# A change to a kernel

A Trainium2 kernel in raw Bass. Each change is traced through the code before it is run; then its result is given, and at the end why.

## The inputs

From the reference program:

~~~python
kernel_name = 'mk_macaron_d1_jaxref_r8_69a2a2'
_drawn_inputs = setup_inputs
def setup_inputs(seed: int=0):
    np.random.seed(seed)
    _w = jnp.asarray
    def _L0_attn_setup():
        import jax, jax.numpy as jnp
        import numpy as np
        COSINE_SIM_SCALE = 8.0
        LN_EPS = 1e-05
        HEADS = 8
        def _l2norm(t, eps=1e-12):
            return t * jax.lax.rsqrt(jnp.sum(t * t, axis=-1, keepdims=True) + eps)
        key = jax.random.key(seed)
        k1, k2, k3 = jax.random.split(key, 3)
        b, n, dim = (2, 256, 128)
        inner = 64
        return {'x': jax.random.normal(k1, (b, n, dim), dtype=jnp.float32), 'ln_w': jnp.ones((dim,), dtype=jnp.float32), 'ln_b': jnp.zeros((dim,), dtype=jnp.float32), 'w_qkv': jax.random.normal(k2, (dim, 3 * inner), dtype=jnp.float32) * 0.02, 'w_out': jax.random.normal(k3, (inner, dim), dtype=jnp.float32) * 0.02}
    _L0_attn_in = _L0_attn_setup()
    def _L0_ffn_setup():
        import jax, jax.numpy as jnp
        import numpy as np
        TEMPERATURE = 0.5
        CAPACITY_FACTOR = 1.25
        TOP_K = 1
        key = jax.random.key(seed)
        ks = jax.random.split(key, 5)
        B, S, D, H, E = (4, 256, 128, 256, 8)
        s = 0.02
        return {'x': jax.random.normal(ks[0], (B, S, D), jnp.float32), 'gate_w': jax.random.normal(ks[1], (E, D), jnp.float32) * s, 'gate_b': jnp.zeros((E,), jnp.float32), 'rms_w': jnp.ones((E,), jnp.float32), 'w1': jax.random.normal(ks[2], (E, D, H), jnp.float32) * s, 'b1': jnp.zeros((E, H), jnp.float32), 'w2': jax.random.normal(ks[3], (E, H, D), jnp.float32) * s, 'b2': jnp.zeros((E, D), jnp.float32)}
    _L0_ffn_in = _L0_ffn_setup()
    _d = {'L0_attn_x': _L0_attn_in['x'], 'L0_attn_ln_w': _L0_attn_in['ln_w'], 'L0_attn_ln_b': _L0_attn_in['ln_b'], 'L0_attn_w_qkv': _L0_attn_in['w_qkv'], 'L0_attn_w_out': _L0_attn_in['w_out'], 'L0_ffn_gate_w': _L0_ffn_in['gate_w'], 'L0_ffn_gate_b': _L0_ffn_in['gate_b'], 'L0_ffn_rms_w': _L0_ffn_in['rms_w'], 'L0_ffn_w1': _L0_ffn_in['w1'], 'L0_ffn_b1': _L0_ffn_in['b1'], 'L0_ffn_w2': _L0_ffn_in['w2'], 'L0_ffn_b2': _L0_ffn_in['b2']}
    _x0 = _d['L0_attn_x']
    _d['L0_attn_x'] = jax.random.normal(jax.random.fold_in(jax.random.key(seed), 1), (2, 1024, 128), dtype=_x0.dtype)
    del _x0
    return _d
def setup_inputs(seed=0):
    import zlib
    import numpy as np
    out = dict(_drawn_inputs(seed))
    spreads = {'L0_attn_ln_w': (1.0, 0.6),
     'L0_attn_ln_b': (0.0, 0.8),
     'L0_ffn_gate_b': (0.0, 0.8),
     'L0_ffn_rms_w': (1.0, 0.6),
     'L0_ffn_b1': (0.0, 0.1),
     'L0_ffn_b2': (0.0, 0.1)}
    factors = {'L0_attn_w_qkv': 4.813, 'L0_attn_w_out': 4.617, 'L0_ffn_gate_w': 8.0}
    for name, (base, spread) in spreads.items():
        noise = np.random.default_rng([zlib.crc32(name.encode()), seed]).standard_normal(out[name].shape)
        drawn = base * np.exp(spread * noise) if base else spread * noise
        out[name] = jnp.asarray(drawn.astype(out[name].dtype))
    for name, factor in factors.items():
        out[name] = (out[name] * factor).astype(out[name].dtype)
    return out
~~~

## The kernel

This version passes the check below. Parts that the changes do not touch are left out, as marked.

~~~python
from contextlib import ExitStack
import concourse.bass as bass
import numpy as np
from concourse import mybir
from concourse.alu_op_type import AluOpType as ALU
P = 128
BATCH, SEQ, DIM = 2, 1024, 128
TOKENS = BATCH * SEQ
TILES = TOKENS // P
GROUP_TILES = 4
GROUP = GROUP_TILES * P
GROUPS = TOKENS // GROUP
# ... lines 13 to 22 left out
QUADS = 2
ROW = 32
HALF = P // 2
SPREAD = ROW // QUADS
BLOCKS = GROUP // ROW
SCALE = 8.0
# ... lines 29 to 31 left out
S_SETS = 3
CORNER_SLOTS = 4
P_SLOTS = 8
PV_LAG = 3
PV_CLOSER = 35
FFN, ATT = 0, 1
Q_GROUPS = SEQ // GROUP
TURNS = 2 * (GROUPS - 1)
LAST = GROUPS - 1
# ... lines 41 to 65 left out
def score_items(q_group):
    full = [[(kt, 0, GROUP, 0)] for kt in range(GROUP_TILES * q_group)]
    d = GROUP_TILES * q_group
    later = [[(d, 64, 448, 0), (d + 3, 448, 64, 448)], [(d + 1, 192, 320, 0), (d + 2, 320, 192, 320)]]
    corners = [(d + i, P * i, HALF, HALF * (i // 2)) for i in range(GROUP_TILES)]
    return full + later + [corners]
def build(nc, x, ln_w, ln_b, w_qkv, w_out, gate_w, gate_b, rms_w, w1, b1, w2, b2, out):
# ... lines 73 to 79 left out
    with ctx:
        def sb(name, shape, dt=f32):
            return ctx.enter_context(nc.sbuf_tensor(name, shape, dt))
        def sem(name):
            return ctx.enter_context(nc.semaphore(name))
# ... lines 85 to 136 left out
        probs = sb("probs", [P, P_SLOTS, 2, GROUP])
# ... lines 138 to 142 left out
        turned_dram = [nc.dram_tensor(f"turned{n}", (P, GROUP), f32, kind="Internal").ap() for n in range(TURNS)]
        ps = ctx.enter_context(nc.psum_tensor("ps", [P, 8, GROUP], f32))
        x_in = [sem(f"x_in{g}") for g in range(GROUPS)]
        small_in, b2_in, rows_in, wqkv_in, wout_in = (sem(n) for n in ("small_in", "b2_in", "rows_in", "wqkv_in", "wout_in"))
        w1_in = [sem(f"w1_in{k}") for k in range(WEIGHT_PARTS)]
        w2_in = [sem(f"w2_in{k}") for k in range(WEIGHT_PARTS)]
        out_stored = sem("out_stored")
        const_self, const_ready = sem("const_self"), sem("const_ready")
        small_t, cols_ready = sem("small_t"), sem("cols_ready")
        first_half_t, first_half_hi = sem("first_half_t"), sem("first_half_hi")
        x_in_first, var_first, rstd_first = sem("x_in_first"), sem("var_first"), sem("rstd_first")
        w1_hi_ready, w1_ready = sem("w1_hi_ready"), sem("w1_ready")
        w2_hi_ready, w2_ready = sem("w2_hi_ready"), sem("w2_ready")
        bn_done, mv_done, var_done, rstd_done, xn_done, ln_t, xf_done = (
            [sem(f"{n}_{kind}") for kind in ("ffn", "att")]
            for n in ("bn_done", "mv_done", "var_done", "rstd_done", "xn_done", "ln_t", "xf_done"))
        hi_done, xT_ready = sem("hi_done"), sem("xT_ready")
        gate_mm, gate_logits_done, gate_self, gate_rms_done, gate_shifted, gate_tanh_done, gate_ready = (
            sem(n) for n in ("gate_mm", "gate_logits_done", "gate_self", "gate_rms_done", "gate_shifted", "gate_tanh_done",
                             "gate_ready"))
        up_done, gelu_done, h_hi_done, split_done, down_done = (
            sem(n) for n in ("up_done", "gelu_done", "h_hi_done", "split_done", "down_done"))
        cols_zero = sem("cols_zero")
        y_evac, y_t, resid = sem("y_evac"), sem("y_t"), sem("resid")
        qkv_mm, qkv_copied, sq_done, seed_done, newton_done, qkn_done, hi16_done, stack_done = (
            sem(n) for n in ("qkv_mm", "qkv_copied", "sq_done", "seed_done", "newton_done", "qkn_done", "hi16_done",
                             "stack_done"))
        stacks_in = [sem(f"stacks_in{p}") for p in range(GROUPS)]
        scores_done, exp_done, mask_done, pv_done = (sem(n) for n in ("scores_done", "exp_done", "mask_done", "pv_done"))
        v_zero = sem("v_zero")
        third_mm, third_copied = sem("third_mm"), sem("third_copied")
        corners_zero = sem("corners_zero")
        corners_in = [sem(f"corners_in{p}") for p in range(GROUPS)]
        o_copied, rden_done, o_scaled_done, o_ready = sem("o_copied"), sem("rden_done"), sem("o_scaled_done"), sem("o_ready")
        o_zero = sem("o_zero")
        job_filled, job_emptied = sem("job_filled"), sem("job_emptied")
        turned, bounced, early_hi = sem("turned"), sem("bounced"), sem("early_hi")
        features_in = {F: sem(f"features_in{F}") for F in range(GROUPS + 1, 2 * GROUPS)}
        y_in = {F: sem(f"y_in{F}") for F in range(GROUPS, 2 * GROUPS - 1)}
        units = [(b, qg, quad) for b in range(BATCH) for qg in range(Q_GROUPS) for quad in range(QUADS)]
        steps = []
        for u, (b, qg, quad) in enumerate(units):
            items = score_items(qg)
            for k, item in enumerate(items):
                for pair in range(2):
                    steps.append(dict(unit=u, b=b, qg=qg, quad=quad, pair=pair, item=item, first=(k == 0),
                                      last=(k == len(items) - 1), local=k, corners=(k == len(items) - 1),
                                      diagonal=any(kt >= GROUP_TILES * qg for kt, *_ in item)))
        masks_until, n_masks = [], 0
        for st in steps:
            n_masks += 2 if st["diagonal"] else 0
            masks_until.append(n_masks)
        quad_steps = len(steps) // 2
        quads_until_unit = [max(i for i, st in enumerate(steps) if st["unit"] == u) // 2 + 1 for u in range(len(units))]
        last_quad = [n - 1 for n in quads_until_unit]
        halves = ((0, 1), (2, 3))
        SEED_OPS = 4
        pairs = len(units) // QUADS
        first_of_pair = [0] + [quads_until_unit[QUADS * i - 1] for i in range(1, pairs)]
        q1, q2, q3 = first_of_pair[1:]
        jobs = [(q1, "ln", LAST), (q1 + 2, "project", (0, 0)), (q1 + 4, "project", (0, 1)),
                (q1 + 5, "qkv", 0), (q1 + 7, "qkv", 1), (q2 + 3, "ffn_ln", 0),
                (q2 + 5, "project", (1, 0)), (q3, "project", (1, 1)),
                (q3 + 2, "project", (2, 0)), (q3 + 4, "project", (2, 1)),
                (quad_steps, "project", (pairs - 1, None))]
        assert len({at for at, *_ in jobs}) == len(jobs)
        job_number = {(kind, arg): n for n, (_, kind, arg) in enumerate(jobs)}
        gate_at = {q2 + 4: GROUPS, quad_steps - 3: GROUPS + 1}
        LATER_GATES = {0: GROUPS + 1, 2: GROUPS + 2, 3: GROUPS + 3}
        TANH_AT = 62
        def gate_of(layer, g):
# ... lines 214 to 223 stand in the diff
            at = jobs[n][0]
            return 13 - output_bank(steps[2 * min(at, quad_steps - 1)]["unit"] // QUADS)
        def pair_of_job(n):
            return steps[2 * min(jobs[n][0], quad_steps - 1)]["unit"] // QUADS
        by_dma = [("features", F) for F in range(GROUPS + 1, 2 * GROUPS)] + [("y", F) for F in range(GROUPS, 2 * GROUPS - 1)]
        turn_number = {what: n for n, what in enumerate(by_dma)}
        ALL_LANDED = 16 * P // ROW
        EARLY = GROUPS, GROUPS + 1
        def landing_slot(n):
            return w_raw[:, GROUP * n:GROUP * n + GROUP]
        def features(F):
            return xf[:, FFN, :] if F <= GROUPS else landing_slot(F - GROUPS - 1)
        def y_rows(F):
            return landing_slot(F - 1)
        def hi_until(F):
            return F + 1 if F < GROUPS else F + 1 - len(EARLY)
        def makes_features(F):
            return F + 1 if F < LAST else F + 2 if F in EARLY else None
        def pv_until(k):
            return k + 1 - (PV_LAG if k < PV_CLOSER else PV_LAG - 1)
        def v_part(quad):
            return slice(SPREAD * quad, SPREAD * quad + HEAD_DIM)
        def v_of(tiles, quad):
            return v_ones[:, tiles, 4 * quad:4 * quad + 4, v_part(quad)]
        def vector_rounds(layer, c, F):
            ends = isinstance(F, int) and F == 2 * GROUPS - 1 and c == CHUNKS - 1
            return c in VECTOR_ROUNDS[layer] and not ends
        def rounded_until(layer, F, c):
            first, second = (len(chunks) for chunks in VECTOR_ROUNDS)
            here = sum(i <= c for i in VECTOR_ROUNDS[layer])
            return first * F + here if layer == 0 else second * F + (first - second) * GROUPS + here
        def ffn_groups(eng, layer, group):
            for g in range(GROUPS):
                group(g)
        def schedule(layer, g):
            if layer == 1:
# ... lines 260 to 266 stand in the diff
        def corner_probs():
            return w_raw[:, V_CORNERS:].rearrange("p (s n h q) -> p s n h q", s=CORNER_SLOTS, n=GROUP_TILES, h=2)
        def corner_slot(unit, pair):
            return (2 * unit + pair) % CORNER_SLOTS
        def v_columns(qkv, quad):
            at = 2 * INNER + INNER // QUADS * quad
            return qkv[:, :, at:at + INNER // QUADS].rearrange("p t (h d) -> p t h d", h=4)
        def zero_fill(eng, tiles, done):
            eng.memset(v_ones[:, tiles, 0:4, HEAD_DIM + 1:ROW], 0.0).then_inc(done, 1)
            eng.memset(v_ones[:, tiles, 4:8, 0:SPREAD], 0.0).then_inc(done, 1)
            eng.memset(v_ones[:, tiles, 4:8, SPREAD + HEAD_DIM + 1:ROW], 0.0).then_inc(done, 1)
        def qkv_banks(p):
            return (BANK_KT, BANK_QT) if p == LAST - 1 else (BANK_QT, BANK_KT)
        def stack_words(stack):
            return stack[:, :, :].rearrange("p h r -> p (h r)").bitcast(f32)
        def newton_steps(p):
            return 3 if p >= LAST - 1 else 4
        def newton_until(p):
            return 3 * sum(newton_steps(i) for i in range(p + 1))
        def inverse_lengths(eng, p, rounds=range(3)):
            eng.wait_ge(seed_done, SEED_OPS * p + SEED_OPS)
            for step in rounds:
                done = newton_until(p - 1) + newton_steps(p) * step
                if done:
                    eng.wait_ge(newton_done, done)
                eng.tensor_tensor(newton[:, :], rnorm[:, :], rnorm[:, :], ALU.mult).then_inc(newton_done, 1)
                eng.wait_ge(newton_done, done + 1)
                eng.tensor_tensor(newton[:, :], newton[:, :], ss[:, :], ALU.mult).then_inc(newton_done, 1)
# ... lines 295 to 334 left out
        def _(sp):
# ... lines 336 to 367 left out
            def bounce(what, dst, done):
# ... lines 369 to 372 left out
                rows = turned_dram[n].rearrange("(u v) (i w z) -> w v i u z", v=ROW, w=P // ROW, z=ROW)
                for w in range(P // ROW):
                    sp.dma_start(dst[ROW * w:ROW * w + ROW, :].rearrange("p (i u z) -> p i u z", i=GROUP_TILES, z=ROW),
                                 rows[w]).then_inc(done, 16)
# ... lines 377 to 380 left out
            for parity, rows in enumerate((bottoms, tops)):
                unused = corner_probs()[rows, :, :, parity, :].rearrange("p s n q -> p (s n) q")
                nothing = o_scaled[rows, 0:2, :].rearrange("p b r -> p (b r)").unsqueeze(1)
                sp.dma_start(unused, nothing.to_broadcast([HALF, CORNER_SLOTS * GROUP_TILES, HALF])).then_inc(corners_zero, 16)
            v_by_parity = v_ones[:, :, :, :].rearrange("p (a b) h r -> p b a (h r)", b=2)
            for p in range(GROUPS):
# ... lines 387 to 390 left out
                for parity, rows in enumerate((tops, bottoms)):
                    sp.dma_start(v_corners()[rows, 2 * p:2 * p + 2, :, :].rearrange("p a h r -> p a (h r)"),
# ... lines 393 to 408 left out
        def _(pe):
            def ln_transpose(kind, n, others):
# ... lines 411 to 413 left out
                for i in range(GROUP_TILES):
                    m = pe.transpose(ps[:, BANK_LN, P * i:P * i + P], xn[:, kind, i, :], ident[:, :])
                m.then_inc(ln_t[kind], 1)
            def first_transposes(half, done):
                for i in halves[half]:
                    pe.wait_ge(xn_done[FFN], i + 1)
                    m = pe.transpose(ps[:, FIRST_BANKS[half], P * i:P * i + P], xn[:, FFN, i, :], ident[:, :])
                m.then_inc(done, 1)
            def gate_product(F, bank=BANK_GATE):
# ... lines 423 to 430 left out
                for strip in range(P // ROW):
                    m = pe.matmul(ps[ROW * strip:ROW * strip + ROW, bank, 0:GROUP_TILES * ROW],
                                  cols[:, COL_GATE:COL_GATE + ROW], tokens[:, strip, :, :], start=True, stop=True)
                m.then_inc(gate_mm, 1)
            def up(layer, F, c, g):
# ... lines 436 to 438 left out
                bank = ps[:, BANK_H + c % RING, :]
# ... lines 440 to 456 left out
            def down(layer, F, c):
                starts = isinstance(F, int) and F == 0 and c % 4 == 0
                w = slice(P * c, P * c + P)
                y = ps[:, BANK_Y, :]
# ... lines 461 to 472 left out
            def y_transposes(F, bank=BANK_YT, ln_groups=GROUPS, att_groups=LAST):
# ... lines 474 to 480 left out
                for i in range(GROUP_TILES):
                    m = pe.transpose(ps[:, bank, P * i:P * i + P], yT[:, P * i:P * i + P], ident[:, :])
                m.then_inc(y_t, 1)
            def ffn_group(layer, g):
                F = GROUPS * layer + g
                last = isinstance(g, int) and g == LAST
# ... lines 487 to 489 left out
                for c in range(CHUNKS):
# ... lines 491 to 494 left out
                    if c + LAG >= CHUNKS and not last:
# ... lines 496 to 510 left out
                    if operands and c == at["ln_transpose"] and not last:
# ... lines 512 to 517 left out
                    if operands and last and c == at["first_scores"]:
                        pe.wait_ge(stacks_in[0], 32)
                        pe.wait_ge(gelu_done, CHUNKS * GROUPS - 2)
                        scores(0)
                    if operands and last and c >= at["att_qkv"]:
                        if c == at["att_qkv"]:
                            pe.wait_ge(gelu_done, CHUNKS * GROUPS)
                        scores(1 + c - at["att_qkv"])
                    if operands and 1 <= g < LAST and c == at["att_qkv"]:
                        qkv_products(g - 1)
            def qkv_products(p):
                if p == 0:
                    pe.wait_ge(wqkv_in, 16)
                pe.wait_ge(xf_done[ATT], p + 1)
                pe.wait_ge(gate_logits_done, p + 2)
                if p:
                    pe.wait_ge(qkv_copied, p)
                for i in range(GROUP_TILES):
                    m = pe.matmul(ps[:, qkv_banks(p)[i // 2], 192 * (i % 2):192 * (i % 2) + 192], xf[:, ATT, P * i:P * i + P],
                                  wqkv_sb[:, :], start=True, stop=True)
                m.then_inc(qkv_mm, 1)
            def third_products(half):
                p = LAST - 1
                if half == 0:
                    pe.wait_ge(xf_done[ATT], p + 1)
                    pe.wait_ge(gate_logits_done, GROUPS)
                    pe.wait_ge(qkv_copied, p)
                for i in halves[half]:
                    m = pe.matmul(ps[:, qkv_banks(p)[half], 192 * (i % 2):192 * (i % 2) + 192], xf[:, ATT, P * i:P * i + P],
                                  wqkv_sb[:, :], start=True, stop=True)
                m.then_inc(qkv_mm if half else third_mm, 1)
# ... lines 549 to 566 stand in the diff
                pair = st["unit"] // QUADS
                bank = output_bank(pair)
                opens, closes = st["first"] and st["quad"] == 0, st["last"] and st["quad"] == QUADS - 1
                if opens and pair == 0:
                    pe.wait_ge(third_copied, 1)
                if opens and pair == 1:
                    pe.wait_ge(resid, GROUP_TILES * GROUPS)
                if opens and pair > 1:
                    pe.wait_ge(job_emptied, sum(at < k for at, *_ in jobs))
                    pe.wait_ge(gate_logits_done, GROUPS + sum(quad < k for quad in gate_at))
                if st["diagonal"]:
                    pe.wait_ge(mask_done, masks_until[s + 1])
                else:
                    pe.wait_ge(exp_done, s + 2)
                if st["corners"]:
                    pe.wait_ge(corners_zero, 32)
                    pe.wait_ge(corners_in[Q_GROUPS * st["b"] + st["qg"]], 32)
                    first_pair = (SEQ // P * st["b"] + GROUP_TILES * st["qg"]) // 2
                    opening = st["qg"] == 0 and st["quad"] == 0
                    parts = [(0, slice(0, 1)), (0, slice(1, 2)), (1, slice(0, 2))] if opening else [(0, slice(0, 2)), (1, slice(0, 2))]
                    for n, tiles in parts:
                        for j in range(4):
                            where = ps[ROW * j:ROW * j + ROW, bank, 2 * P * n:2 * P * n + 2 * P].rearrange("p (b q) -> p b q", b=2)
                            m = pe.matmul(where[:, tiles, 0:HALF], v_corners()[:, first_pair + n, 4 * st["quad"] + j, :],
                                          corner_probs()[:, corner_slot(st["unit"], j // 2), 2 * (j % 2) + n, tiles, :],
                                          start=False, stop=(closes and n == 1))
                else:
                    for n, (kt, q0, width, at) in enumerate(st["item"]):
                        for j in range(4):
                            m = pe.matmul(ps[ROW * j:ROW * j + ROW, bank, q0:q0 + width],
                                          v_ones[:, SEQ // P * st["b"] + kt, 4 * st["quad"] + j, :],
                                          probs[:, (s + j // 2) % P_SLOTS, j % 2, at:at + width],
                                          start=(opens and n == 0), stop=False)
                m.then_inc(pv_done, 1)
            def fill(n):
                at, kind, arg = jobs[n]
                bank = ps[:, job_bank(n), :]
# ... lines 604 to 611 left out
                if kind in ("ln", "ffn_ln"):
                    norm = ATT if kind == "ln" else FFN
                    pe.wait_ge(xn_done[norm], GROUP_TILES * (LAST + 1 if kind == "ln" else GROUPS + 1))
                    for i, tile in enumerate(tiles):
# ... lines 616 to 620 left out
                elif kind == "project":
                    pair, half = arg
                    pe.wait_ge(o_ready, pair + 1)
# ... lines 624 to 626 left out
            def keep_busy(times):
                for _ in range(times):
                    pe.matmul(ps[:, BANK_H + RING - 1, 0:P], ones[:, :], ones[:, :], start=True, stop=True)
            pe.wait_ge(const_self, 1)
            keep_busy(WARM_UP)
            pe.wait_ge(const_ready, 1)
            first_transposes(0, first_half_t)
            keep_busy(2)
            first_transposes(1, ln_t[FFN])
            pe.wait_ge(small_in, 64)
            pe.transpose(ps[:, BANK_GATE, 0:SMALL], small[:, :], ident[0:SMALL, 0:SMALL])
            pe.wait_ge(b2_in, 16)
            pe.matmul(ps[:, BANK_GATE, COL_B2:COL_B2 + 1], b2_sb[:, :], ones[0:EXPERTS, 0:1],
                      start=True, stop=True).then_inc(small_t, 1)
            keep_busy(2)
            for c in range(LAG):
                up(0, 0, c, 0)
            ffn_groups(nc.tensor, 0, lambda g: ffn_group(0, g))
            pe.wait_ge(wout_in, 16 * HEADS)
            next_job = 0
            def scores_of(s):
                st = steps[s]
                if st["first"] and s % 2 == 0:
                    pe.wait_ge(stacks_in[Q_GROUPS * st["b"] + st["qg"]], 32)
                if s == 4:
                    pe.wait_ge(resid, GROUP_TILES * LAST)
                    pe.wait_ge(xf_done[ATT], LAST)
                    pe.wait_ge(y_evac, GROUPS)
                    pe.wait_ge(xf_done[FFN], GROUPS)
                if s >= 4:
                    scores(s)
            def outputs(k):
                nonlocal next_job
# ... lines 660 to 666 stand in the diff
                        fill(next_job)
                        next_job += 1
                    if quad in gate_at:
# ... lines 670 to 684 stand in the diff
                    y_transposes(LAST, BANK_YT_LAST)
            outputs(quad_steps)
            outputs(quad_steps + 1)
            ffn_groups(nc.tensor, 1, lambda g: ffn_group(1, g))
            for i, bank in enumerate(END_BANKS):
                pe.wait_ge(y_evac, 2 * GROUPS + i)
                pe.transpose(ps[:, bank, P * i:P * i + P], yT[:, P * i:P * i + P], ident[:, :]).then_inc(y_t, 1)
        @block.scalar
        def _(act):
            def turned_features(F):
                act.wait_ge(ln_t[FFN], F + 1)
                act.wait_ge(xT_ready, F)
                act.wait_ge(gate_mm, F)
                nc.scalar.activation(xf[:, FFN, :], ps[:, BANK_LN, :], ACT.Copy).then_inc(xf_done[FFN], 1)
                act.wait_ge(xf_done[FFN], F + 1)
            def high_features(F):
                g = F % GROUPS
                if F < GROUPS:
                    turned_features(F)
                else:
                    act.wait_ge(features_in[F], ALL_LANDED)
                nc.scalar.activation(xT_hi[:, g * GROUP:g * GROUP + GROUP], features(F), ACT.Copy).then_inc(hi_done, 1)
            def affine_features(p):
                act.wait_ge(ln_t[ATT], p + 1)
                act.wait_ge(qkv_mm, p)
                nc.scalar.activation(xf[:, ATT, :], ps[:, BANK_LN, :], ACT.Identity, bias=cols[:, COL_LNB:COL_LNB + 1],
                                     scale=cols[:, COL_LNW:COL_LNW + 1]).then_inc(xf_done[ATT], 1)
            def qkv_halves(p):
                return [(half, ps[:, qkv_banks(p)[half], 0:384].rearrange("p (t c) -> p t c", t=2)) for half in range(2)]
# ... lines 714 to 718 left out
            def copy_qkv(p):
# ... lines 720 to 725 left out
                for half, qkv in qkv_halves(p):
                    for quad in range(QUADS):
                        last = nc.scalar.activation(v_of(slice(4 * p + 2 * half, 4 * p + 2 * half + 2), quad),
                                                    v_columns(qkv, quad), ACT.Copy)
                last.then_inc(qkv_copied, 1)
            def high_stacks(p):
                act.wait_ge(qkn_done, 2 * p + 2)
                if p:
                    act.wait_ge(stacks_in[p - 1], 32)
                for dst, which in high_parts():
                    nc.scalar.activation(dst, twice(which), ACT.Copy).then_inc(hi16_done, 1)
            def gate_tanh_of(F):
                act.wait_ge(gate_shifted, F + 1)
                nc.scalar.activation(gate_tanh[:, :, :], gate_tmp[:, :, :], ACT.Tanh, scale=-1.0).then_inc(gate_tanh_done, 1)
            def gelu(layer, F, c):
                n = CHUNKS * F + c
                act.wait_ge(up_done, n + 1)
                slot = c % RING
                bias = cols[:, COL_B1 + c:COL_B1 + c + 1]
                if not (isinstance(n, int) and n < RING):
                    act.wait_ge(split_done, n - RING + 1)
                    act.wait_ge(down_done, n - RING + 1)
                first = nc.scalar.activation(h[:, slot, :], ps[:, BANK_H + slot, :], ACT.Gelu, bias=bias)
                if not vector_rounds(layer, c, F):
                    nc.scalar.activation(h_hi[:, slot, :], ps[:, BANK_H + slot, :], ACT.Gelu, bias=bias).then_inc(gelu_done, 1)
                else:
                    first.then_inc(gelu_done, 1)
            def exp_scores(s):
                act.wait_ge(scores_done, s + 1)
                if s >= P_SLOTS:
                    act.wait_ge(pv_done, (s - P_SLOTS) // 2 + 1)
# ... lines 757 to 763 stand in the diff
                    act.wait_ge(y_t, F)
                if F > GROUPS:
                    act.wait_ge(turned, turn_number["y", F - 1] + 1)
                at_end = isinstance(F, int) and F == 2 * GROUPS - 1
                width = P if at_end else GROUP
                for q0 in range(0, GROUP, width):
                    nc.scalar.activation(yT[:, q0:q0 + width], ps[:, BANK_Y, q0:q0 + width], ACT.Identity,
                                         bias=cols[:, COL_B2:COL_B2 + 1]).then_inc(y_evac, 1)
            def ffn_group(layer, g):
                F = GROUPS * layer + g
                last = isinstance(g, int) and g == GROUPS - 1
                first = isinstance(g, int) and g == 0
                operands = layer == 0
                at = schedule(layer, g)
                for c in range(CHUNKS):
                    if layer == 0 and first and c in (1, 2, 5):
                        weight_hi((1, 2, 5).index(c) + 1)
                    if operands and last and c == CHUNKS - LAG:
                        nc.scalar.activation(table_use[:, 1:2], ones[:, 0:1], ACT.Exp)
                        exp_scores(0)
                        affine_features(g - 1)
                    if operands and last and c == CHUNKS - LAG + 1:
                        exp_scores(1)
                        exp_scores(2)
                    if c == CHUNKS - 1:
                        evacuate_y(F)
                    if c + LAG < CHUNKS:
                        gelu(layer, F, c + LAG)
                    elif not last:
# ... lines 793 to 795 left out
                            square_qk(g - 2)
                        if c == at["qk_copy"]:
                            copy_qkv(g - 2)
                        if c == at["qk_high"]:
                            high_stacks(g - 2)
                    if operands and 1 <= g < LAST and c == at["att_copy"]:
                        affine_features(g - 1)
                    if makes_features(F) and c == at["ln_copy"]:
                        high_features(makes_features(F))
                    if c == at["gate_tanh"] and gate_of(layer, g) is not None:
                        gate_tanh_of(gate_of(layer, g))
            def weight_hi(k):
                part = slice(PART * k, PART * k + PART)
                act.wait_ge(w2_in[k], 16)
                nc.scalar.activation(w2_hi[:, part], w2_raw[:, part], ACT.Copy).then_inc(w2_hi_ready, 1)
            act.wait_ge(const_self, 3)
            nc.scalar.activation(table_use[:, 0:1], ones[:, 0:1], ACT.Gelu)
            act.wait_ge(first_half_t, 1)
            nc.scalar.activation(xT_hi[:, 0:GROUP // 2], ps[:, BANK_LN, 0:GROUP // 2], ACT.Copy).then_inc(first_half_hi, 1)
            act.wait_ge(ln_t[FFN], 1)
            nc.scalar.activation(xT_hi[:, GROUP // 2:GROUP], ps[:, FIRST_BANKS[1], GROUP // 2:GROUP], ACT.Copy).then_inc(hi_done, 1)
            weight_hi(0)
            act.wait_ge(cols_ready, 1)
            for c in range(LAG):
                gelu(0, 0, c)
            act.wait_ge(xT_ready, 1)
            for half in range(2):
                part = slice(GROUP // 2 * half, GROUP // 2 * half + GROUP // 2)
# ... lines 824 to 830 stand in the diff
            for c in range(LAG):
                gelu(1, GROUPS, c)
            ffn_groups(nc.scalar, 1, lambda g: ffn_group(1, g))
            third = GROUP_TILES * LAST + halves[1][0]
            act.wait_ge(resid, GROUP_TILES * GROUPS + third + 1)
            nc.scalar.dma_start(out_d[:, third:third + 1, :], x_sb[:, third:third + 1, :]).then_inc(out_stored, 16)
        @block.vector
        def _(dve):
            def x_tile(g, i):
                return x_sb[:, ds(4 * g + i, 1), :].rearrange("p a d -> p (a d)")
            def stats(kind, g, tiles):
                for i in tiles:
                    dve.bn_stats(bn_part[:, kind, i, :], x_tile(g, i)).then_inc(bn_done[kind], 1)
            def wait_stats(kind, n):
                dve.wait_ge(bn_done[kind], GROUP_TILES * n + GROUP_TILES)
                dve.wait_ge(rstd_done[kind], n)
            def aggregate(kind, tiles=range(GROUP_TILES)):
                for i in tiles:
                    dve.bn_aggr(mean_var[:, kind, i, :], bn_part[:, kind, i, :]).then_inc(mv_done[kind], 1)
            def normalise(kind, n, g, tiles=range(GROUP_TILES)):
                dve.wait_ge(rstd_done[kind], n + 1)
                if n <= GROUPS:
                    dve.wait_ge(ln_t[kind], n)
                for i in tiles:
                    dve.tensor_scalar(xn[:, kind, i, :], x_tile(g, i), mean_var[:, kind, i, 0:1], rstd[:, kind, i:i + 1],
                                      ALU.subtract, ALU.mult).then_inc(xn_done[kind], 1)
            def per_tile(v):
                return v.unsqueeze(2).to_broadcast([P, GROUP_TILES, EXPERTS])
            def per_expert(v):
                return v.unsqueeze(1).to_broadcast([P, GROUP_TILES, EXPERTS])
            def gate_logits(F, bank=BANK_GATE):
                dve.wait_ge(gate_mm, F + 1)
                dve.transpose(gate_rows[:, :, :].rearrange("p t r -> p (t r)"),
                              ps[:, bank, 0:GROUP_TILES * ROW]).then_inc(gate_logits_done, 1)
# ... lines 865 to 919 left out
            def residual(F, g, tiles=range(GROUP_TILES), bank=BANK_YT, transposed=1):
# ... lines 921 to 926 left out
                for i in tiles:
                    xi = x_tile(g, i)
                    y = y_rows(F) if landed else ps[:, bank, :]
# ... lines 930 to 949 left out
            def copy_third():
                p = LAST - 1
                dve.wait_ge(qkn_done, 2 * p)
                for half, (made, copied) in enumerate(((third_mm, third_copied), (qkv_mm, qkv_copied))):
                    dve.wait_ge(made, p + 1 if half else 1)
                    qkv = ps[:, qkv_banks(p)[half], 0:384].rearrange("p (t c) -> p t c", t=2)
                    for quad in range(QUADS):
                        last = dve.tensor_copy(v_of(slice(4 * p + 2 * half, 4 * p + 2 * half + 2), quad), v_columns(qkv, quad))
# ... lines 958 to 970 left out
            def ffn_group(layer, g):
                F = GROUPS * layer + g
                last = isinstance(g, int) and g == LAST
# ... lines 974 to 978 left out
                for c in range(CHUNKS):
# ... lines 980 to 983 left out
                    elif not last:
# ... lines 985 to 1031 left out
                    if operands and last and c == CHUNKS - 1:
# ... lines 1033 to 1056 left out
            def first_halves():
                for half, landed in enumerate((x_in_first, x_in[0])):
# ... lines 1059 to 1062 left out
                    pair = slice(2 * half, 2 * half + 2)
                    dve.wait_ge(mv_done[FFN], 2 * half + 2)
                    dve.tensor_scalar(var_eps[:, FFN, pair], mean_var[:, FFN, pair, 1], LN_EPS, None,
# ... lines 1066 to 1084 left out
            def output(pair):
                dve.wait_ge(pv_done, quads_until_unit[QUADS * pair + QUADS - 1])
                dve.transpose(o_blocks[:, :, :].rearrange("p b r -> p (b r)"), ps[:, output_bank(pair), :]).then_inc(o_copied, 1)
                dve.wait_ge(o_copied, pair + 1)
                split_rows = o_blocks[:, :, :].rearrange("p b (q s) -> p b q s", q=QUADS)
                dve.reciprocal(rden[:, :, :], split_rows[:, :, :, HEAD_DIM]).then_inc(rden_done, 1)
                dve.wait_ge(rden_done, pair + 1)
                if pair == 0:
# ... lines 1093 to 1097 left out
                dve.wait_ge(o_scaled_done, pair + 1)
                if pair:
                    dve.wait_ge(job_filled, job_number["project", (pair - 1, 1)] + 1)
                dve.transpose(o_feat[:, :], o_scaled[:, :, :].rearrange("p b r -> p (b r)")).then_inc(o_ready, 1)
            def empty(n):
                _, kind, arg = jobs[n]
                bank = ps[:, job_bank(n), :]
# ... lines 1105 to 1109 left out
                elif kind == "qkv":
# ... lines 1111 to 1114 left out
                    for quad in range(QUADS):
                        last = dve.tensor_copy(v_of(slice(t0, t0 + 2), quad), v_columns(qkv, quad))
                    last.then_inc(job_emptied, 1)
# ... lines 1118 to 1122 left out
                elif kind == "project":
                    pair, half = arg
                    b, qg, _ = units[QUADS * pair]
# ... lines 1126 to 1140 left out
            for half, rounded in enumerate((first_half_hi, hi_done)):
                part = slice(GROUP // 2 * half, GROUP // 2 * half + GROUP // 2)
                dve.wait_ge(rounded, 1)
                low = dve.tensor_tensor(xT_lo[:, part], ps[:, FIRST_BANKS[half], part], xT_hi[:, part].bitcast(f32), ALU.subtract)
            low.then_inc(xT_ready, 1)
            dve.wait_ge(small_t, 1)
            dve.tensor_copy(cols[:, 0:SMALL + 1], ps[:, BANK_GATE, 0:SMALL + 1]).then_inc(cols_ready, 1)
# ... lines 1148 to 1160 left out
            for n, (at, kind, arg) in enumerate(jobs[:-1]):
# ... lines 1162 to 1201 left out
            for i, bank in enumerate(END_BANKS):
                residual(2 * GROUPS - 1, LAST, (i,), bank, transposed=i + 1)
        @block.gpsimd
        def _(pool):
# ... lines 1206 to 1226 left out
            def ffn_group(layer, g):
                F = GROUPS * layer + g
                last = isinstance(g, int) and g == LAST
# ... lines 1230 to 1253 left out
            pool.memset(stack_words(q_stack), 0.0).then_inc(const_self, 1)
            pool.memset(stack_words(k_stack), 0.0).then_inc(const_self, 1)
            pool.memset(wout_sb[:, :], 0.0).then_inc(const_self, 1)
            for quad in range(QUADS):
                one = SPREAD * quad + HEAD_DIM
                pool.memset(v_ones[:, :, 4 * quad:4 * quad + 4, one:one + 1], 1.0).then_inc(const_self, 1)
            pool.wait_ge(var_first, 1)
            pool.tensor_tensor(rstd[:, FFN, 0:2], var_eps[:, FFN, 0:2], neg_half[:, 0:1].to_broadcast([P, 2]),
                               ALU.pow).then_inc(rstd_first, 1)
            pool.wait_ge(var_done[FFN], 1)
            pool.tensor_tensor(rstd[:, FFN, 2:4], var_eps[:, FFN, 2:4], neg_half[:, 0:1].to_broadcast([P, 2]),
                               ALU.pow).then_inc(rstd_done[FFN], 1)
            zero_fill(pool, slice(TILES // 2, TILES), const_self)
            pool.wait_ge(w2_hi_ready, 1)
            pool.wait_ge(xn_done[FFN], GROUP_TILES)
            pool.tensor_tensor(w2_lo[:, 0:PART], w2_raw[:, 0:PART], w2_hi[:, 0:PART].bitcast(f32),
                               ALU.subtract).then_inc(w2_ready, 1)
            ffn_group(0, 0)
            for g in range(1, GROUPS):
                ffn_group(0, g)
            for s, st in enumerate(steps):
                if not st["diagonal"]:
                    continue
                pool.wait_ge(exp_done, s + 1)
                if st["corners"]:
                    if st["unit"] < 2:
                        pool.wait_ge(w1_ready, WEIGHT_PARTS)
                        pool.wait_ge(w2_ready, WEIGHT_PARTS)
# ... lines 1282 to 1288 stand in the diff
                                           channel_multiplier=-1).then_inc(mask_done, 1)
                    pool.wait_ge(mask_done, masks_until[s])
                else:
                    for _, _, _, at in st["item"]:
                        region = probs[:, s % P_SLOTS, :, at:at + HALF]
                        pool.affine_select(region, region, [[0, 2], [1, HALF]], ALU.is_ge, 0.0, base=HALF,
                                           channel_multiplier=-1).then_inc(mask_done, 1)
                if s == 7:
                    ln_twice(LAST)
                if s == 2 * last_quad[2] + 1:
                    ln_once(GROUPS)
                if s == 2 * last_quad[5] + 1:
                    gate_root(GROUPS)
                    ln_once(GROUPS + 1)
                if s == 2 * last_quad[6] + 1:
                    ln_once(GROUPS + 2)
            ffn_groups(nc.gpsimd, 1, lambda g: ffn_group(1, g))
_INPUTS = ["L0_attn_x", "L0_attn_ln_w", "L0_attn_ln_b", "L0_attn_w_qkv", "L0_attn_w_out", "L0_ffn_gate_w", "L0_ffn_gate_b",
           "L0_ffn_rms_w", "L0_ffn_w1", "L0_ffn_b1", "L0_ffn_w2", "L0_ffn_b2"]
def kernel(**inputs):
    import concourse.bacc as bacc
    from concourse.bass_utils import run_bass_kernel_spmd
    nc = bacc.Bacc("TRN2", target_bir_lowering=False, num_devices=1)
    arrays, args = {}, []
    for name in _INPUTS:
        a = np.ascontiguousarray(inputs[name])
        arrays[f"in_{name}"] = a
        args.append(nc.dram_tensor(f"in_{name}", a.shape, mybir.dt.from_np(a.dtype), kind="ExternalInput").ap())
# ... lines 1317 to 1319 left out
~~~

## The check

Each version is built for the chip and then run in the instruction-level simulator with its race detector on. The run must end, and the outputs must be finite and agree with the reference within bounds. A version can fail by a data race, a semaphore race, a deadlock, NaN or inf, wrong values, a read of memory that it has not written, or a refusal by the build. The simulator fills memory that was never written with NaN and refuses most reads of bytes that still belong to an earlier tile. The race detector takes semaphore waits and drains, with what follows from them, as order. Queue order serves between TensorE's matmuls and transposes, except in the row-tile case below; on another engine it does not order a compute instruction's write after an earlier compute instruction's read, whatever the distance. It also counts as data races, when nothing orders them, two engines on one PSUM bank and 32-partition quadrant, reads included; two matmuls from different row tiles of one tiling mode into one bank and quadrant; and two Pool instructions in which different Q7 cores both read or both write the same 16 partitions, the cores being counted from each operand's start partition. A wait on an engine's compute instruction covers its earlier compute instructions. Most reads of SBUF or PSUM bytes last written under another tensor's name are refused, padding included.

## Change 1, to the kernel above

~~~diff
--- before.py
+++ after.py
@@ -214,10 +214,16 @@
             return g if layer == 0 else LATER_GATES.get(g)
         def gate_product_of(layer, g):
             return g if layer == 0 else LATER_GATES.get(g) if g else None
+        issued = [s for s, st in enumerate(steps) if not (st["corners"] and st["pair"])]
+        place = {s: r for r, s in enumerate(issued)}
+        def exps_until(s):
+            return s + 2 if steps[s]["corners"] else s + 1
         def score_set(s):
-            return s % 2 if s < 4 else (s - 2) % S_SETS
+            r = place[s]
+            return r % 2 if r < 4 else (r - 2) % S_SETS
         def set_reader(s):
-            return s - 2 if s in (2, 3) else None if s == 4 or s < 2 else s - S_SETS
+            r = place[s]
+            return issued[r - 2] if r in (2, 3) else None if r == 4 or r < 2 else issued[r - S_SETS]
         def output_bank(pair):
             return 7 - pair % 2
         def job_bank(n):
@@ -260,7 +266,8 @@
                 return AT_FIRST if g == 0 else AT_END if g == LAST else AT_SECOND
             return (AT_ZERO, AT_ONE, AT_THIRD, AT_LAST)[g]
         def step_width(s):
-            return max(at + width for _, _, width, at in steps[s]["item"])
+            width = max(at + width for _, _, width, at in steps[s]["item"])
+            return 2 * width if steps[s]["corners"] else width
         V_CORNERS = TILES // 2 * HEADS * ROW
         def v_corners():
             return w_raw[:, 0:V_CORNERS].rearrange("p (a h r) -> p a h r", a=TILES // 2, h=HEADS)
@@ -549,18 +556,22 @@
             def scores(s):
                 st = steps[s]
                 if set_reader(s) is not None:
-                    pe.wait_ge(exp_done, set_reader(s) + 1)
-                for n, (kt, q0, width, at) in enumerate(st["item"]):
+                    pe.wait_ge(exp_done, exps_until(set_reader(s)))
+                products = [(st["pair"], n, 0) for n in range(len(st["item"]))]
+                if st["corners"]:
+                    products = [(pair, n, P * pair) for pair in range(2) for n in range(GROUP_TILES)]
+                for pair, n, offset in products:
+                    kt, q0, width, at = st["item"][n]
                     p = Q_GROUPS * st["b"] + st["qg"]
                     kp, k0 = Q_GROUPS * st["b"] + kt // GROUP_TILES, P * (kt % GROUP_TILES)
                     first_row, keys = (HALF * (n % 2), HALF) if st["corners"] else (0, P)
                     for hd in range(2):
-                        j = 2 * st["pair"] + hd
+                        j = 2 * pair + hd
                         rows = slice(ROW * j, ROW * j + ROW)
-                        m = pe.matmul(ps[first_row:first_row + keys, 2 * score_set(s) + hd, at:at + width],
+                        m = pe.matmul(ps[first_row:first_row + keys, 2 * score_set(s) + hd, offset + at:offset + at + width],
                                       kT[rows, kp, st["quad"], k0:k0 + keys],
                                       qT[rows, p, st["quad"], q0:q0 + width], start=True, stop=True)
-                m.then_inc(scores_done, 1)
+                m.then_inc(scores_done, 2 if st["corners"] else 1)
             def pv(k):
                 s = 2 * k
                 st = steps[s]
@@ -660,7 +671,7 @@
                 for quad in range(max(pv_until(k - 1), 0), pv_until(k)):
                     if quad == quad_steps - 1:
                         for c in range(LAG):
-                            pe.wait_ge(exp_done, len(steps) - 2 + c // 2 + 1)
+                            pe.wait_ge(exp_done, len(steps))
                             up(1, GROUPS, c, 0)
                     pv(quad)
                     if jobs[next_job][0] == quad:
@@ -670,15 +681,12 @@
                         pe.wait_ge(job_emptied, next_job)
                         gate_product(gate_at[quad], 13 - output_bank(steps[2 * quad]["unit"] // QUADS))
             for k in range(quad_steps):
-                short = steps[2 * k]["last"] and k < quad_steps - 1
                 if k == PV_LAG - 1:
                     third_products(0)
                 scores_of(2 * k)
-                if short:
-                    outputs(k)
-                scores_of(2 * k + 1)
-                if not short:
-                    outputs(k)
+                if not steps[2 * k]["corners"]:
+                    scores_of(2 * k + 1)
+                outputs(k)
                 if k == PV_LAG - 1:
                     third_products(1)
                 if k == PV_LAG:
@@ -757,7 +765,7 @@
                 width = step_width(s)
                 bank = 2 * score_set(s)
                 nc.scalar.activation(probs[:, s % P_SLOTS, :, 0:width], ps[:, bank:bank + 2, 0:width], ACT.Exp,
-                                     scale=SCALE).then_inc(exp_done, 1)
+                                     scale=SCALE).then_inc(exp_done, 2 if steps[s]["corners"] else 1)
             def evacuate_y(F):
                 act.wait_ge(down_done, CHUNKS * F + CHUNKS)
                 if 0 < F <= GROUPS:
@@ -824,7 +832,7 @@
                 copied = nc.scalar.activation(xf[:, FFN, part], ps[:, FIRST_BANKS[half], part], ACT.Copy)
             copied.then_inc(xf_done[FFN], 1)
             ffn_groups(nc.scalar, 0, lambda g: ffn_group(0, g))
-            for s in range(3, len(steps)):
+            for s in issued[3:]:
                 exp_scores(s)
                 if s == TANH_AT:
                     gate_tanh_of(GROUPS)
@@ -1282,7 +1290,7 @@
                     else:
                         pool.wait_ge(pv_done, quads_until_unit[st["unit"] - 2])
                     for n, rows in enumerate((slice(0, HALF), slice(HALF, P))):
-                        packed = probs[rows, s % P_SLOTS, :, 0:P]
+                        packed = probs[rows, (s - st["pair"]) % P_SLOTS, :, P * st["pair"]:P * st["pair"] + P]
                         spread = corner_probs()[rows, corner_slot(st["unit"], st["pair"]), :, n, :]
                         pool.wait_ge(mask_done, masks_until[s] - 2 + n)
                         pool.affine_select(spread, packed, [[0, GROUP_TILES], [1, HALF]], ALU.is_ge, 0.0, base=0,
~~~

### Trace

1. The hunks, in order.
- Hunk 1: `issued` drops the second corners step of each unit; `score_set` and `set_reader` count by place in `issued`; `exps_until` is new. Touches score banks 0 to 5 and `exp_done`.
- Hunk 2: `step_width` doubles for corners; touches the extent of the Exp.
- Hunk 3: `scores` issues both pairs of a corners step into one set, pair 1 at column offset 128; `scores_done` rises by 2; the wait uses `exps_until`.
- Hunk 4: the wait before `up(1, GROUPS, c, 0)` becomes `exp_done >= len(steps)`.
- Hunk 5: the `short` order goes; `scores_of(2 * k + 1)` is skipped for corners.
- Hunk 6: the corners Exp raises `exp_done` by 2.
- Hunk 7: ScalarE loops over `issued[3:]`; the `TANH_AT` test stays inside.
- Hunk 8: GpSimd reads `packed` from the even step's slot, at columns `P * pair`.

2. Counts. Q_GROUPS is 2, so there are 8 units. `score_items(0)` has 3 items (6 steps), `score_items(1)` has 7 (14 steps). Units start at s = 0, 6, 12, 26, 40, 46, 52, 66; the total is 80. Corners steps are 4, 10, 24, 38, 44, 50, 64, 78, and 5, 11, 25, 39, 45, 51, 65, 79 are dropped. `issued` has 72 entries and begins 0, 1, 2, 3, 4, 6, 7, 8, 9, 10, 12. Is 62 still issued, so that `gate_tanh_of(GROUPS)` runs? Unit 6 covers 52 to 65 with corners at 64, so 62 is kept.

3. Semaphore totals. After the scores of step s, `scores_done` is s + 1, or s + 2 for corners; `exp_done` follows the same rule and ends at 80. The wait `act.wait_ge(scores_done, s + 1)` at s = 4 asks for 5; the counter goes from 4 to 6 in one increment, which is the only one that can meet it. `pool.wait_ge(exp_done, s + 1)` asks for 5 at s = 4 and 6 at s = 5, both met by the same increment. Whether the detector objects to a wait for a value that one increment steps over, the Trainium skill does not say; the increment that meets each wait is unique.

4. The new matmul pattern. For a corners step the set is banks `2 * score_set(s) + hd`. `corners` gives width 64 and `at = HALF * (i // 2)`, and `first_row = HALF * (n % 2)`. With `rows = slice(ROW * j, ROW * j + ROW)` and `j = 2 * pair + hd`, both operands start at partition 32j, so j names the row tile; the Trainium skill, TensorE: Matmul & The Clock Gate, states that the row position comes from where the operands start in SBUF. At s = 4, `score_set` is (4 - 2) % 3 = 2, banks 4 and 5. The sixteen matmuls run:
- pair 0, n = 0: bank 4 from rows 0:32, bank 5 from rows 32:64, partitions 0:64, columns 0:64.
- pair 0, n = 1: partitions 64:128, columns 0:64. n = 2 and 3 repeat this at columns 64:128.
- pair 1, n = 0: bank 4 from rows 64:96, bank 5 from rows 96:128, partitions 0:64, columns 128:192.
- pair 1, n = 1 to 3: the remaining quarters, up to column 256.

5. Do two row tiles now write one bank and quadrant with no wait between? Bank 4, partitions 0:64, is written by pair 0, n = 2 from row tile 0 and, four matmuls later, by pair 1, n = 0 from row tile 64. Both have 32 contraction rows and 64 output partitions, the same tiling mode. The loop `for pair, n, offset in products` holds no wait, and the single increment comes after it. Before the change each step kept one row tile per bank, and a set changed row tile only behind the `exp_done` wait on `set_reader`. That wait now stands before the whole loop only. The Trainium skill, PSUM — Partial Sum Buffer, states that different row tiles may not access one bank at the same time, that software must synchronise them, and that disjoint addresses in the same bank and quadrant still collide. The check excludes row tiles from queue order. Nothing closes this: it is a race in banks 4 and 5 at s = 4, and again at each later corners step.

6. Does anything fail before s = 4? Steps 0 to 3 have place equal to s, the same sets 0, 1, 0, 1 and the same readers; `exps_until` gives s + 1 for them. `scores_of(4)` runs at k = 2 behind the four unchanged waits under `if s == 4`. The change in order at k = 2 is that `outputs(2)` now follows the scores of step 4 rather than sitting between 4 and 5. Nothing earlier differs.

7. Set reuse. Step 6 has place 5, set 0, reader `issued[2]` = 2. Step 7 has place 6, set 1, reader 3. Step 8 has place 7, set 2, reader 4, and waits for `exp_done >= 6`, the corners Exp. At the end, step 78 has place 71, set 69 % 3 = 0, reader `issued[68]` = 75, wait 76. Each overwrite follows the Exp that read the set.

8. The last quad. Step 76 has place 69 and set 1, step 77 set 2, step 78 set 0. `exp_done >= 80` covers every Exp, which is at least as strong as the old 79 and 80. Exp 78 waits for `pv_done >= 36`; `pv_until(38)` is 37, so that `pv` is already issued and no cycle forms there.

9. The Exp and the mask. `step_width(4)` is 2 × 128 = 256; columns 0:256 of both banks are written on all 128 partitions by step 4, so no unwritten PSUM is read. The output `probs[:, 4, :, 0:256]` fits in 512 columns. GpSimd at s = 5 reads slot (5 - 1) % 8 = 4, columns 128:256, the data of heads 2 and 3, shape [64, 2, 128] as before. The next writer of slot 4 is Exp 12, which waits for `pv_done >= 3`; `pv(2)` waits for `mask_done >= masks_until[5]`, so both masks precede the overwrite. Slot 5 is skipped at s = 5; its next writer, Exp 13, has no earlier reader to fear. Slot 3 is skipped at s = 11; Exp 19 waits for `pv_done >= 6`, past `pv(1)`, its last reader.

10. Values and build. `start=True` clears written-bits only, and every score matmul overwrites its own columns, so pair 0's data survives pair 1's matmuls. Output partitions start at 0 or 64 and columns stay inside one bank. No allocation grows. Whether the builder itself refuses the row-tile pattern cannot be read from the printed lines; this is raw Bass, and the check lists the case under the race detector.

11. Progress with the new PE order. At k = 5, scores 10 wait for reader `issued[6]` = 7, `exp_done >= 8`; Exp 7 needs only its scores. Exp 8 and 9 need `pv_done >= 1`, issued in `outputs(3)`. Exp 10 needs `pv_done >= 2`, from `outputs(4)`. Each needed `pv` is issued before the wait, apart from job waits whose lines are left out.

12. Weighing. The unordered writes from row tiles 0 and 64 into bank 4, and 32 and 96 into bank 5, occur on every schedule, first at s = 4, and precede any effect of the stepped-over semaphore values, which is only a possibility. Indices, slots and counts otherwise agree. The forecast is a data race of the PSUM row-tile kind in the first corners step.

Verdict before the run: it fails with a data race (chance of passing: 7 in 100).

### Result

The version failed with a data race.

~~~text
PsumBankConflict: PSUM bank conflict (core 0): PE WRITE(ps) and the earlier PE WRITE(ps) both use PSUM bank 4, partitions 0-31, and nothing orders them: the earlier instruction is PE instruction #486 and engine PE is only synchronized with PE instructions through #475. PSUM collision: two Tensor Engine matmuls from different row tiles (stationary operands at SBUF partitions 0 and 64, tiling mode 32x64) write the same PSUM bank quadrant (partitions 0-63 and 0-63) without ordering. The PE array runs different row tiles of one tiling mode concurrently; on trn2 this is NRT error 1004 (PSUM_COLLISION) at 4 or more fp32 columns per matmul and silently wrong sums at 1-2 columns.
Prior Instruction I-936 :  PE Matmult out=[dt.float32@ps_set+2112:[[4096, 64], [1, 64]]] in=[dt.float16@qT_set+256:[[4096, 32], [1, 64]], dt.float16@kT_set+256:[[4096, 32], [1, 64]]] start_tensor_calc=True stop_tensor_calc=True tile_size=(32, 64) tile_position=(0, 0) 
Current Instruction I-940 :  PE Matmult out=[dt.float32@ps_set+2176:[[4096, 64], [1, 64]]] in=[dt.float16@qT_set+262144:[[4096, 32], [1, 64]], dt.float16@kT_set+262144:[[4096, 32], [1, 64]]] start_tensor_calc=True stop_tensor_calc=True tile_size=(32, 64) tile_position=(64, 0) 
~~~

## Trying a fix

Step 5 found this: I-936 is pair 0 on row tile 0 and I-940 is pair 1 on row tile 64, both in `ps` bank 4, partitions 0-63. The repair must complete pair 0 before pair 1; one wait also covers row tiles 32 and 96 in bank 5.

~~~diff
--- before.py
+++ after.py
@@ -572,5 +572,8 @@
                                       kT[rows, kp, st["quad"], k0:k0 + keys],
                                       qT[rows, p, st["quad"], q0:q0 + width], start=True, stop=True)
-                m.then_inc(scores_done, 2 if st["corners"] else 1)
+                    if st["corners"] and pair == 0 and n == GROUP_TILES - 1:
+                        m.then_inc(scores_done, 1)
+                        pe.wait_ge(scores_done, s + 1)
+                m.then_inc(scores_done, 1)
             def pv(k):
                 s = 2 * k
@@ -760,5 +763,5 @@
                     first.then_inc(gelu_done, 1)
             def exp_scores(s):
-                act.wait_ge(scores_done, s + 1)
+                act.wait_ge(scores_done, exps_until(s))
                 if s >= P_SLOTS:
                     act.wait_ge(pv_done, (s - P_SLOTS) // 2 + 1)
~~~

The last pair 0 matmul raises `scores_done` to s + 1, and TensorE waits for it before pair 1, which raises it to s + 2. The Exp now waits for s + 2 at corners, so it cannot start after half the products. Totals stay at 80, and the new wait needs only matmuls already issued. The remaining risk is a later fault that the first stop hid, in `exp_done` rising by 2 or in left-out waits; the printed counts agree. Chance of passing: 85 in 100.

The patched version passed the check.

The run confirms that the wait between the pairs clears the race, and the check found no second fault behind it; the patched version was not run on a chip. The patch cures the fault. It gives up the overlap of pair 1's matmuls with pair 0's, and keeps the single corners Exp and its `exp_done` rise by 2. The changed ScalarE wait follows from the code, but no run tested it alone.

## Why change 1 failed

The rule that decides is that different row tiles of one tiling mode may not write one bank and quadrant unless software orders them, as step 5 cites, and neither queue order nor disjoint columns replace that order. In the passing kernel each step kept one row tile per bank, and a reused set waited on `exp_done`. A chip would be harmed too: the message gives error 1004 at 4 or more fp32 columns, and these matmuls write 64 (not run).

The trace in hindsight. Step 5 decided it, naming the bank, the partitions and both row tiles before the run. The doubt of step 3 is settled for `exp_done`: the patched version keeps its increments by 2 and GpSimd's stepped-over wait values, and passes. For `scores_done`, the patched version raises it twice by 1, and ScalarE waits for s + 2 at corners. The doubt of step 10 is settled: the build did not refuse the pattern, the race detector caught it. The race in bank 5 named in steps 5 and 12 was not reported, and the same wait closes it. Step 11 set aside job waits whose lines are left out.

To carry over. When matmuls are put into one PSUM bank set, list for each bank and quadrant the start partition of the operands. Where that start changes within one tiling mode, check for an explicit drain of TensorE or for a wait that cannot pass before the earlier matmul has completed: on its own increment, on that of a later matmul, as in the patch, or on that of another engine which waited for one of these, as `exp_done` in the passing kernel. Disjoint columns and queue order do not separate row tiles.
